# A change to a kernel

A Trainium2 kernel in Tile for eight cores. Each change is traced through the code before it is run; then its result is given, and at the end why.

## The inputs

From the reference program:

~~~python
kernel_name = 'mk_seq_preln_d1_jaxref_r4_dba53b'
~~~

The reference program's inputs, by name, type and shape, before any split over the cores:

~~~text
L0_attn_hidden_states: bfloat16 [8, 1024, 256]
L0_attn_cos: bfloat16 [256, 16]
L0_attn_sin: bfloat16 [256, 16]
L0_attn_wq: bfloat16 [256, 256]
L0_attn_bq: bfloat16 [256]
L0_attn_wk: bfloat16 [256, 256]
L0_attn_wv: bfloat16 [256, 256]
L0_attn_bv: bfloat16 [256]
L0_attn_wo: bfloat16 [256, 256]
L0_attn_bo: bfloat16 [256]
L0_ffn_gate_w: bfloat16 [16, 256]
L0_ffn_Wg: bfloat16 [16, 512, 256]
L0_ffn_Wu: bfloat16 [16, 512, 256]
L0_ffn_Wd: bfloat16 [16, 256, 512]
L0_ffn_Ws_g: bfloat16 [512, 256]
L0_ffn_Ws_u: bfloat16 [512, 256]
L0_ffn_Ws_d: bfloat16 [256, 512]
~~~

## The kernel

This version passes the check below. Parts that the changes do not touch are left out, as marked.

~~~python
from concourse import mybir
import concourse.bass as bass
from concourse.replica_groups import get_cc_xor_peer_info
BF = mybir.dt.bfloat16
F32 = mybir.dt.float32
I32 = mybir.dt.int32
AF = mybir.ActivationFunctionType
OP = mybir.AluOpType
AX = mybir.AxisListType
PSUM = bass.MemoryType.PSUM
ALL = [list(range(8))]
EPS = 1e-5
NT = 8
NE = 16
ENGS = (mybir.EngineType.PE, mybir.EngineType.Activation, mybir.EngineType.DVE, mybir.EngineType.Pool, mybir.EngineType.SP)
CAP = 128
ND = 6
NF = 6
SAFE = 60.0
SEARCH = 5
def input_shard_spec():
    return {"L0_attn_hidden_states": (("core_a", "core_b", "hbm"), None, None)}
def kernel(tc, ins, outs):
    nc = tc.nc
    x_in = ins["L0_attn_hidden_states"]
    wtp_ = tc.tile_pool(name="wtp", bufs=1)
    wtp = wtp_.__enter__()
    const = tc.tile_pool(name="const", bufs=1)
    cp = const.__enter__()
    dram_ = tc.tile_pool(name="dram", bufs=1, space=bass.MemoryType.DRAM)
    dram = dram_.__enter__()
    atc_ = tc.tile_pool(name="atc", bufs=1)
    ac = atc_.__enter__()
    nc.scalar.preload_act_table_set("natural_log_exp_and_others")
    x_sb = ac.tile([128, NT, 256], BF, name="x_sb")
    xr = x_in[0].rearrange("(t p) d -> p t d", p=128)
    wraw = {nm: ac.tile([128, 2, 256], BF, name=f"{nm}_sb") for nm in ("wv", "wo")}
    uS = cp.tile([128, 4, 512], BF, name="uS")
    for i, nm in enumerate(("wk", "wq")):
        wraw[nm] = uS[:, i, :].rearrange("p (k n) -> p k n", k=2)
    def load_w(eng, nm):
        eng.dma_start(wraw[nm][:], ins["L0_attn_" + nm][:, :].rearrange("(k p) n -> p k n", p=128))
    brow = ac.tile([1, 256], BF, name="brow")
    cs_sb = ac.tile([128, 2, 2, 16], BF, name="cs_sb")
    bv_bc = ac.tile([128, 256], BF, name="bv_bc")
    bo_row = ac.tile([1, 256], BF, name="bo_row")
    gw_sb = ac.tile([16, 256], BF, name="gw_sb")
# ... lines 48 to 59 left out
    bo_col = ac.tile([128, 2], BF, name="bo_col")
    nc.sync.dma_start(bo_col[:], ins["L0_attn_bo"][:].rearrange("(k p) -> p k", p=128))
    bo_bc = ac.tile([128, 2, 128], BF, name="bo_bc")
    nc.sync.dma_start(gw_sb[:], ins["L0_ffn_gate_w"][:, :])
    idf = cp.tile([128, 128], F32, name="idf")
# ... lines 65 to 67 left out
    idb = cp.tile([128, 128], BF, name="idb")
    nc.gpsimd.tensor_copy(idb[:], idf[:])
    epsb = cp.tile([128, 1], F32, name="epsb")
    nc.vector.memset(epsb[:], EPS)
    one1 = ac.tile([1, 1], BF, name="one1")
    nc.vector.memset(one1[:], 1.0)
    gS = cp.tile([128, 4, 512], BF, name="gS")
    nc.vector.memset(gS[:, 0, :], 0.0)
    wpad = {}
    for nm in ("wk", "wq"):
        wpad[nm] = ac.tile([128, 2, 16, 32], BF, name=f"{nm}_pad")
        nc.vector.memset(wpad[nm][:], 0.0)
    bpad = ac.tile([1, 20, 32], BF, name="bpad")
    nc.gpsimd.memset(bpad[:], 0.0)
    nc.gpsimd.memset(bpad[:, 16:20, 16:17], 1.0)
    vA = ac.tile([128, NT, 16, 32], BF, name="vA")
    nc.gpsimd.memset(vA[:, :, :, 16:32], 0.0)
    nc.gpsimd.memset(vA[:, :, :, 16:17], 1.0)
    csp = ac.tile([128, 2, 2, 4, 32], BF, name="csp")
    rot = ac.tile([128, 4, 32], BF, name="rot")
    blk4 = ac.tile([128, 4], BF, name="blk4")
# ... lines 89 to 105 left out
    wTg = wtp.tile([128, 2, 17, 512], BF, name="wTg", offset=0)
    wTu = wtp.tile([128, 2, 17, 512], BF, name="wTu", offset=2 * 17 * 1024)
    wTd = wtp.tile([128, 4, 17, 256], BF, name="wTd", offset=4 * 17 * 1024)
    x1 = cp.tile([128, NT, 256], F32, name="x1")
    h2x = cp.tile([128, NT, 288], BF, name="h2x")
    hd = dram.tile([1024, 288], BF, name="hd")
    acc = [dram.tile([1024, 256], F32, name=f"acc{a}") for a in range(2)]
    se = cp.tile([128, 1024], F32, name="se")
    rmh = cp.tile([128, 2], F32, name="rmh")
    h2T = cp.tile([128, 2, 1024], BF, name="h2T")
    gwT = cp.tile([128, 2, 16], BF, name="gwT")
    st = cp.tile([128, NT, 16], F32, name="stk")
    def load_weights(names, e0, n):
        wg, wu, wd = names
        for dst, src in ((wTg, wg), (wTu, wu)):
            for k in range(2):
                nc.sync.dma_start(dst[:, k, e0:e0 + n, :].rearrange("p e f -> p (e f)"), src[:, k * 128:(k + 1) * 128], transpose=True)
        for k in range(4):
            nc.sync.dma_start(wTd[:, k, e0:e0 + n, :].rearrange("p e f -> p (e f)"), wd[:, k * 128:(k + 1) * 128], transpose=True)
    def layernorm(pool, src, t0, n, tag, rstd=True):
        st_ = pool.tile([128, n, 6], F32, name=f"st_{tag}", tag=f"st{n}")
        mv = pool.tile([128, n, 2], F32, name=f"mv_{tag}", tag=f"mv{n}")
        for i in range(n):
            nc.vector.bn_stats(st_[:, i, :], src[:, t0 + i, :])
        for i in range(n):
            nc.vector.bn_aggr(mv[:, i, :], st_[:, i, :])
        rs = pool.tile([128, n], F32, name=f"rs_{tag}", tag=f"rs{n}")
        if rstd:
            ln_rstd(mv, rs)
        return mv, rs
    def ln_rstd(mv, rs):
        nc.scalar.activation(rs[:], mv[:, :, 1], AF.Ln, bias=epsb[:])
        nc.scalar.activation(rs[:], rs[:], AF.Exp, scale=-0.5)
    tri = cp.tile([128, 128], BF, name="tri")
    onesb = cp.tile([128, 128], BF, name="onesb")
    slotc = cp.tile([128, 1], F32, name="slotc")
    grp = cp.tile([128, 8, 16], BF, name="grp")
    nslotc = cp.tile([128, 1], F32, name="nslotc")
    jp = cp.tile([128, 2], F32, name="jp")
    nc.gpsimd.memset(onesb[:], 1.0)
    def routing_consts():
# ... lines 147 to 149 left out
        sl_i = ac.tile([128, 1], I32, name="sl_i")
# ... lines 151 to 153 left out
        grp1 = ac.tile([128, 16], F32, name="grp1")
        nc.vector.tensor_reduce(grp1[:], idf[:].rearrange("p (j e) -> p e j", e=16), AX.X, OP.add)
        nc.gpsimd.tensor_copy(grp[:], grp1[:].unsqueeze(1).broadcast_to([128, 8, 16]))
        jw_i = ac.tile([128, 8, 16], I32, name="jw_i")
        nc.gpsimd.iota(jw_i[:], pattern=[[1, 8], [0, 16]], base=1, channel_multiplier=0)
        jw = ac.tile([128, 128], F32, name="jw")
# ... lines 160 to 163 left out
    with tc.tile_pool(name="att", bufs=1) as ap_, tc.tile_pool(name="pp", bufs=4) as ppool, \
            tc.tile_pool(name="wk", bufs=2) as wk, tc.tile_pool(name="wk1", bufs=1) as wk1, \
            tc.tile_pool(name="sc", bufs=2, space=PSUM) as scp, \
            tc.tile_pool(name="avp", bufs=1, space=PSUM) as avp, \
            tc.tile_pool(name="misc", bufs=1, space=PSUM) as mp:
        def misc(dt=F32):
            return mp.tile([128, 512 if dt == F32 else 1024], dt, name="m_f" if dt == F32 else "m_b", tag="m")
        xn = ap_.tile([128, NT, 256], BF, name="xn")
        xT = ap_.tile([128, 2, 1024], BF, name="xT")
        qT = [ap_.tile([128, 1024], BF, name=f"qT{g}") for g in range(4)]
        kT = [ap_.tile([128, 1024], BF, name=f"kT{g}") for g in range(4)]
        bcol = ap_.tile([128, 2, 4], F32, name="bcol")
        csT = ap_.tile([128, 2, 256], BF, name="csT")
        nmax = ap_.tile([128, 2, 4, 4], F32, name="nmax")
        flag = ap_.tile([1, 1], I32, name="flag")
        att = xn
        def ln1(hf, ln):
            mv, rs = ln
            for i in range(4):
                t = hf * 4 + i
                (nc.gpsimd if i == 3 else nc.vector).tensor_scalar(xn[:, t, :], x_sb[:, t, :], mv[:, i, 0:1], rs[:, i:i + 1],
                                        op0=OP.subtract, op1=OP.mult)
        def ln1_tr(hf, first=False):
            tp = misc(BF)
            for k in range(2):
                for i in range(4):
                    nc.tensor.transpose(tp[:, k * 512 + i * 128:k * 512 + (i + 1) * 128], xn[:, hf * 4 + i, k * 128:(k + 1) * 128], idb[:])
            if first:
                for k in range(2):
                    nc.scalar.copy(xT[:, k, hf * 512:(hf + 1) * 512], tp[:, k * 512:(k + 1) * 512])
            else:
                nc.vector.tensor_copy(xT[:, :, hf * 512:(hf + 1) * 512], tp[:].rearrange("p (k n) -> p k n", k=2))
        def proj_mm(ps, nm, g, hf):
            for k in range(2):
                nc.tensor.matmul(ps, lhsT=wpad[nm][:, k, 4 * g:4 * g + 4, :].rearrange("p h d -> p (h d)"),
                                 rhs=xT[:, k, hf * 512:(hf + 1) * 512], start=(k == 0), stop=(k == 1))
        def proj(g, a, hf):
            dst, nm = ((qT[g], "wq"), (kT[g], "wk"))[a]
            ps = misc()
            proj_mm(ps[:], nm, g, hf)
            nc.vector.tensor_scalar(dst[:, hf * 512:(hf + 1) * 512], ps[:], bcol[:, a, g:g + 1], None, op0=OP.add)
        def cs_tr():
            mb = misc(BF)
            for a in range(2):
                for t in range(2):
                    nc.tensor.transpose(mb[:, a * 256 + t * 128:a * 256 + t * 128 + 128],
                                        csp[:, a, t].rearrange("p h d -> p (h d)"), idb[:])
            nc.vector.tensor_copy(csT[:].rearrange("p a n -> p (a n)"), mb[:, 0:512])
        def rope(g, a):
            dst = (qT, kT)[a][g]
            ps = misc()
            nc.tensor.matmul(ps[:, 0:256], lhsT=rot[:].rearrange("p h d -> p (h d)"), rhs=dst[:, 768:1024], start=True, stop=True)
            t1 = wk1.tile([128, 256], BF, name="t1", tag="t1")
            t2 = wk1.tile([128, 256], BF, name="t2", tag="t2")
            nc.vector.tensor_tensor(t2[:], ps[:, 0:256], csT[:, 1, :], op=OP.mult)
            nc.vector.tensor_tensor(t1[:], dst[:, 768:1024], csT[:, 0, :], op=OP.mult)
            nc.vector.tensor_tensor(dst[:, 768:1024], t1[:], t2[:], op=OP.add)
        def vproj(t0):
            ps = misc()
            for i in range(2):
                for k in range(2):
                    nc.tensor.matmul(ps[:, i * 256:(i + 1) * 256], lhsT=xT[:, k, (t0 + i) * 128:(t0 + i + 1) * 128], rhs=wraw["wv"][:, k, :],
                                     start=(k == 0), stop=(k == 1))
            nc.vector.tensor_tensor(vA[:, t0:t0 + 2, :, 0:16], ps[:].rearrange("p (t h d) -> p t h d", t=2, d=16),
                                    bv_bc[:].rearrange("p (h d) -> p h d", d=16).unsqueeze(1).broadcast_to([128, 2, 16, 16]), op=OP.add)
        sgw = ap_.tile([128, 16], F32, name="sgw")
        xg = ap_.tile([128, NT, 16], F32, name="xg")
        wog = ap_.tile([128, 2, 3, 16], BF, name="wog")
        tmp = {}
        def gate_prep():
            mb = misc(BF)
            for k in range(2):
                nc.tensor.transpose(mb[:, k * 16:k * 16 + 16], gw_sb[:, k * 128:(k + 1) * 128], idb[0:16, 0:16])
            nc.vector.tensor_copy(gwT[:].rearrange("p k e -> p (k e)"), mb[:, 0:32])
        def wo_tr():
            mb = misc(BF)
            for c in range(2):
                for k in range(2):
                    nc.tensor.transpose(mb[:, k * 256 + c * 128:k * 256 + (c + 1) * 128], wraw["wo"][:, c, k * 128:(k + 1) * 128], idb[:])
            woT = tmp["woT"] = wk.tile([128, 2, 256], BF, name="woT", tag="osb")
            nc.vector.tensor_copy(woT[:].rearrange("p k n -> p (k n)"), mb[:, 0:512])
        def wo_gate():
            ps = misc()
            for c in range(2):
                for k in range(2):
                    nc.tensor.matmul(ps[:, c * 16:(c + 1) * 16], lhsT=tmp["woT"][:, k, c * 128:(c + 1) * 128], rhs=gwT[:, k, :],
                                     start=(k == 0), stop=(k == 1))
            for k in range(2):
                nc.tensor.matmul(ps[:, 32:48], lhsT=onesb[:], rhs=gwT[:, k, :], start=(k == 0), stop=(k == 1))
            nc.vector.tensor_copy(sgw[:], ps[:, 32:48])
            r = wk.tile([128, 2, 16], F32, name="wr", tag="wr")
# ... lines 255 to 259 left out
        def x_tr(hf):
            mb = misc(BF)
            for k in range(2):
                for i in range(4):
                    nc.tensor.transpose(mb[:, k * 512 + i * 128:k * 512 + (i + 1) * 128], x_sb[:, hf * 4 + i, k * 128:(k + 1) * 128], idb[:])
            xr_ = tmp["x", hf] = wk.tile([128, 2, 512], BF, name="xr_", tag="sq")
            nc.vector.tensor_copy(xr_[:].rearrange("p k n -> p (k n)"), mb[:])
        def x_gate(hf):
            ps = misc()
            for i in range(4):
                n = 0
                for l in (tmp["x", hf][:, :, i * 128:(i + 1) * 128], bo_bc[:]):
                    for k in range(2):
                        nc.tensor.matmul(ps[:, i * 16:(i + 1) * 16], lhsT=l[:, k, :], rhs=gwT[:, k, :], start=(n == 0), stop=(n == 3))
                        n += 1
            nc.vector.tensor_copy(xg[:, hf * 4:hf * 4 + 4, :].rearrange("p t e -> p (t e)"), ps[:, 0:64])
        sqs = {}
        def square(g, a):
            sq = wk.tile([128, 1024], BF, name="sq", tag="sq")
            src = (qT, kT)[a][g]
            nc.gpsimd.tensor_tensor(sq[:], src[:], src[:], op=OP.mult)
            sqs[(g, a)] = sq
        def norms(g, a):
            sq = sqs.pop((g, a))
            ps = misc()
            for t in range(8):
                nc.tensor.matmul(ps[:, t * 4:t * 4 + 4], lhsT=sq[:, t * 128:(t + 1) * 128], rhs=blk4[:], start=True, stop=True)
            nc.vector.tensor_reduce(nmax[:, a, g, :], ps[:, 0:32].rearrange("p (t h) -> p h t", h=4), AX.X, OP.max)
        fl = {}
        def set_flag_a():
            ps = misc()
            for a in range(2):
                nc.tensor.transpose(ps[0:16, a * 128:(a + 1) * 128], nmax[:, a].rearrange("p g h -> p (g h)"), idf[:])
            n2 = wk1.tile([16, 2], F32, name="n2", tag="n2")
            nc.vector.tensor_reduce(n2[:], ps[0:16, 0:256].rearrange("p (a n) -> p a n", a=2), AX.X, OP.max)
            pr = wk1.tile([16, 1], F32, name="pr", tag="pr")
            nc.vector.tensor_tensor(pr[:], n2[:, 0:1], n2[:, 1:2], op=OP.mult)
            un = wk1.tile([16, 1], BF, name="un", tag="un")
            nc.vector.tensor_scalar(un[:], pr[:], (4.0 * SAFE) ** 2, None, op0=OP.is_le)
            fl["un"] = un
        def set_flag_b():
            ps2 = misc()
            nc.tensor.matmul(ps2[0:1, 0:1], lhsT=fl["un"][:], rhs=one16[:], start=True, stop=True)
            nc.vector.tensor_copy(flag[:], ps2[0:1, 0:1])
        one16 = ap_.tile([16, 1], BF, name="one16")
        nc.gpsimd.memset(one16[:], 1.0)
        one128 = ap_.tile([1, 128], BF, name="one128")
        nc.gpsimd.memset(one128[:], 1.0)
        def soft(qh, lgp, mv, rs):
            t0 = qh * 4
            u = wk.tile([128, 4, 16], F32, name="u", tag="u")
            nc.vector.tensor_tensor(u[:], lgp, xg[:, t0:t0 + 4, :], op=OP.add)
            ms = wk.tile([128, 4, 16], F32, name="ms", tag="ms")
            nc.vector.tensor_tensor(ms[:], mv[:, :, 0:1].broadcast_to([128, 4, 16]), sgw[:].unsqueeze(1).broadcast_to([128, 4, 16]), op=OP.mult)
            nc.vector.tensor_tensor(u[:], u[:], ms[:], op=OP.subtract)
            nc.vector.tensor_tensor(u[:], u[:], rs[:].unsqueeze(2).broadcast_to([128, 4, 16]), op=OP.mult)
            mx = wk.tile([128, 4, 1], F32, name="mx", tag="mx")
            nc.vector.tensor_reduce(mx[:, :, 0], u[:], AX.X, OP.max)
            nc.vector.tensor_tensor(u[:], u[:], mx[:].broadcast_to([128, 4, 16]), op=OP.subtract)
            nc.scalar.activation(u[:], u[:], AF.Exp)
            sm = wk.tile([128, 4, 1], F32, name="sm", tag="sm")
            nc.vector.tensor_reduce(sm[:, :, 0], u[:], AX.X, OP.add)
            nc.vector.reciprocal(sm[:], sm[:])
            nc.vector.tensor_tensor(st[:, t0:t0 + 4, :], u[:], sm[:].broadcast_to([128, 4, 16]), op=OP.mult)
        def score_cols(qh):
            sth = st[:, qh * 4:qh * 4 + 4, :]
            hi = h2x[:, qh * 4:qh * 4 + 4, 256:272]
            nc.gpsimd.tensor_copy(hi, sth)
            nc.gpsimd.tensor_tensor(h2x[:, qh * 4:qh * 4 + 4, 272:288], sth, hi, op=OP.subtract)
        def se_half(qh, ps, eng):
            st8 = wk.tile([128, 4, 8, 16], F32, name="st8", tag="sq")
            nc.vector.tensor_copy(st8[:], st[:, qh * 4:qh * 4 + 4, :].unsqueeze(2).broadcast_to([128, 4, 8, 16]))
            for i in range(4):
                nc.tensor.transpose(ps[:, i * 128:(i + 1) * 128], st8[:, i].rearrange("p j e -> p (j e)"), idf[:])
            eng(se[:, qh * 512:(qh + 1) * 512], ps)
            nc.vector.tensor_reduce(rmh[:, qh:qh + 1], se[:, qh * 512:(qh + 1) * 512], AX.X, OP.max)
        def route_mm(lgp, aT):
            for i in range(4):
                n = 0
                for k in range(2):
                    for j in range(3):
                        nc.tensor.matmul(lgp[:, i, :], lhsT=aT[:, k, i * 128:(i + 1) * 128], rhs=wog[:, k, j, :], start=(n == 0), stop=(n == 5))
                        n += 1
        def store_h2(qh):
            nc.sync.dma_start(hd[qh * 512:(qh + 1) * 512, :].rearrange("(t p) d -> p t d", p=128), h2x[:, qh * 4:qh * 4 + 4, :])
        def post0():
            tl = {}
            def a_tr():
                aT = tl["aT"] = wk1.tile([128, 2, 512], BF, name="aT", tag="aT")
                mb = misc(BF)
                for i in range(4):
                    for k in range(2):
                        nc.tensor.transpose(mb[:, k * 512 + i * 128:k * 512 + i * 128 + 128], att[:, i, k * 128:(k + 1) * 128], idb[:])
                nc.vector.tensor_copy(aT[:].rearrange("p k n -> p (k n)"), mb[:])
            def wo(i2):
                ps = misc()
                for i in range(2):
                    tt = i2 * 2 + i
                    o = ps[:, i * 256:(i + 1) * 256]
                    for k in range(2):
                        nc.tensor.matmul(o, lhsT=tl["aT"][:, k, tt * 128:(tt + 1) * 128], rhs=wraw["wo"][:, k, :], start=(k == 0), stop=False)
                    nc.tensor.matmul(o, lhsT=one128[:], rhs=bo_row[:], start=False, stop=True)
                t0 = i2 * 2
                nc.vector.tensor_tensor(x1[:, t0:t0 + 2, :].rearrange("p t d -> p (t d)"), ps[:],
                                        x_sb[:, t0:t0 + 2, :].rearrange("p t d -> p (t d)"), op=OP.add)
            def ln2():
                tl["ln"] = layernorm(wk, x1, 0, 4, "b0")
            def norm():
                mv, rs = tl["ln"]
                for i in range(4):
                    nc.vector.tensor_scalar(h2x[:, i, 0:256], x1[:, i, :], mv[:, i, 0:1], rs[:, i:i + 1], op0=OP.subtract, op1=OP.mult)
            def route():
                ps = misc()
                lgp = ps[:, 0:64].rearrange("p (t e) -> p t e", e=16)
                route_mm(lgp, tl["aT"])
                soft(0, lgp, *tl["ln"])
                score_cols(0)
            def h_tr():
                mb = misc(BF)
                for i in range(4):
                    for k in range(2):
                        nc.tensor.transpose(mb[:, k * 512 + i * 128:k * 512 + i * 128 + 128], h2x[:, i, k * 128:(k + 1) * 128], idb[:])
                nc.vector.tensor_copy(h2T[:, :, 0:512], mb[:].rearrange("p (k n) -> p k n", k=2))
            def scores():
                ps = misc()
                se_half(0, ps[:], nc.vector.tensor_copy)
                store_h2(0)
            return [a_tr, lambda: wo(0), lambda: wo(1), ln2, norm, h_tr, route, scores]
        def post1(a_part):
            ws, aT, atb = a_part
            nc.vector.tensor_copy(aT[:, 1, :], atb)
            for i in range(4):
                nc.tensor.matmul(ws[:, i // 2, (i % 2) * 256:(i % 2) * 256 + 256], lhsT=aT[:, 1, i * 128:(i + 1) * 128], rhs=wraw["wo"][:, 1, :],
                                 start=False, stop=True, skip_group_check=True)
            lgt = avp.tile([128, 512], F32, name="lgt", tag="av")
            lgp = lgt[:, 0:64].rearrange("p (t e) -> p t e", e=16)
            route_mm(lgp, aT)
            xps = ws[:, 0:2, :].rearrange("p b (t d) -> p (b t) d", t=2)
            mv, rs = layernorm(wk, xps, 0, 4, "b1")
            soft(1, lgp, mv, rs)
            sps = misc()
            se_half(1, sps[:], nc.scalar.copy)
            nmr = wk.tile([128, 4], F32, name="nmr", tag="nmr")
            nc.vector.scalar_tensor_tensor(nmr[:], mv[:, :, 0], -1.0, rs[:], op0=OP.mult, op1=OP.mult)
            for i in range(4):
                nc.scalar.activation(h2x[:, 4 + i, 0:256], xps[:, i, :], AF.Identity, scale=rs[:, i:i + 1], bias=nmr[:, i:i + 1])
            score_cols(1)
            store_h2(1)
            nc.scalar.copy(x1[:, 4:8, :].rearrange("p (b t) d -> p b (t d)", b=2), ws[:, 0:2, :])
            mb = misc(BF)
            for k in range(2):
                for i in range(4):
                    nc.tensor.transpose(mb[:, k * 512 + i * 128:k * 512 + i * 128 + 128], h2x[:, 4 + i, k * 128:(k + 1) * 128], idb[:])
            nc.vector.tensor_copy(h2T[:, :, 512:1024], mb[:].rearrange("p (k n) -> p k n", k=2))
        def shared_gu(j, ft):
            ps = misc()
            for k in range(2):
                nc.tensor.matmul(ps[:], lhsT=(wTg, wTu)[j][:, k, 0, ft * 128:ft * 128 + 128], rhs=h2T[:, k, 0:512],
                                 start=(k == 0), stop=(k == 1))
            nc.vector.tensor_copy((gS, uS)[j][:, ft, :], ps[:])
        tails = []
        def attention(side):
            tiles = [(qh, g, kt, h) for qh in range(2) for g in range(4) for kt in range(8) for h in range(4)]
            queue = []
            cur = {}
            held = []
            def av_step(n):
                while n and queue:
                    (qh, g, kt, h), p, i = queue.pop(0)
                    n -= 1
                    if kt == 0 and h == 0:
                        cur[0] = avp.tile([128, 512], F32, name="av", tag="av")
                    o = cur[0]
                    nc.tensor.matmul(o[h * 32:(h + 1) * 32, :], lhsT=vA[:, kt, 4 * g + h, :], rhs=p[:, i, :],
                                     start=(kt == 0), stop=(kt == 7))
                    if kt == 7 and h == 3:
                        osb = wk.tile([128, 512], BF, name="osb", tag="osb")
                        nc.vector.tensor_copy(osb[:], o[:])
                        tails.append(lambda: finish(qh, g, osb))
                        break
            def finish(qh, g, osb):
                tr = misc(BF)
                for q in range(4):
                    nc.tensor.transpose(tr[:, q * 128:(q + 1) * 128], osb[:, q * 128:(q + 1) * 128], idb[:])
                v = tr[:, 0:512].rearrange("p (q h d) -> p q h d", q=4, h=4)
                rc = wk.tile([128, 4, 4, 1], F32, name="rc", tag="rc")
                nc.vector.reciprocal(rc[:], v[:, :, :, 16:17])
                nc.vector.tensor_tensor(att[:, qh * 4:qh * 4 + 4, g * 64:(g + 1) * 64].rearrange("p q (h d) -> p q h d", d=16),
                                        v[:, :, :, 0:16], rc[:].broadcast_to([128, 4, 4, 16]), op=OP.mult)
            n3 = (len(tiles) + 2) // 3
            for T in range(n3):
                part = tiles[3 * T:3 * T + 3]
                fs = side.get(T, ())
                s = scp.tile([128, 3, 512], F32, name="s", tag="s")
                if not fs or any(getattr(f, "light", False) for f in fs):
                    nc.tensor.matmul(s[:, 0, :], lhsT=idb[:], rhs=xT[:, 0, 0:512], start=True, stop=True)
                for i, (qh, g, kt, h) in enumerate(part):
                    nc.tensor.matmul(s[:, i, :], lhsT=kT[g][h * 32:h * 32 + 32, kt * 128:(kt + 1) * 128],
                                     rhs=qT[g][h * 32:h * 32 + 32, qh * 512:(qh + 1) * 512], start=True, stop=True)
                p = ppool.tile([128, 3, 512], BF, name="p", tag="p")
                n = len(part)
                nc.scalar.activation(p[:, 0:n, :], s[:, 0:n, :], AF.Exp, scale=0.25)
                new = [(x, p, i) for i, x in enumerate(part)]
                av_step(4)
                queue.extend(held)
                held = new
                for f in fs:
                    f()
                if tails and T % 32 not in (1, 2):
                    tails.pop(0)()
            av_step(9)
            ws = scp.tile([128, 3, 512], F32, name="s", tag="s")
            for b in range(2):
                nc.tensor.matmul(ws[:, b, :], lhsT=idb[:], rhs=x_sb[:, 4 + 2 * b:6 + 2 * b, :].rearrange("p t d -> p (t d)"),
                                 start=True, stop=False, skip_group_check=True)
                nc.tensor.matmul(ws[:, b, :].rearrange("p (t d) -> p t d", t=2), lhsT=one128[:], rhs=bo_row[:].unsqueeze(1).broadcast_to([1, 2, 256]),
                                 start=False, stop=False, skip_group_check=True)
            aT = wk1.tile([128, 2, 512], BF, name="aT", tag="aT")
            mb = misc(BF)
            for i in range(4):
                nc.tensor.transpose(mb[:, i * 128:(i + 1) * 128], att[:, 4 + i, 0:128], idb[:])
            nc.vector.tensor_copy(aT[:, 0, :], mb[:, 0:512])
            queue.extend(held)
            av_step(9)
            for i in range(4):
                nc.tensor.matmul(ws[:, i // 2, (i % 2) * 256:(i % 2) * 256 + 256], lhsT=aT[:, 0, i * 128:(i + 1) * 128], rhs=wraw["wo"][:, 0, :],
                                 start=False, stop=False, skip_group_check=True)
            while tails:
                tails.pop(0)()
            wb = scp.tile([128, 3, 1024], BF, name="sb", tag="s")
            for i in range(4):
                nc.tensor.transpose(wb[:, 2, i * 128:(i + 1) * 128], att[:, 4 + i, 128:256], idb[:])
            return ws, aT, wb[:, 2, 0:512]
        def light(f):
            def g():
                f()
            g.light = True
            return g
        def first_pass(side):
            at = (48, 50, 51, 53, 57, 59, 61, 63)
            for t, f, li in zip(at, post0(), (0, 0, 0, 1, 1, 0, 1, 1)):
                side.setdefault(t, []).append(light(f) if li else f)
            t = 64
            for ft in range(4):
                for j in range(2):
                    side.setdefault(t, []).append(lambda j=j, ft=ft: shared_gu(j, ft))
                    t += 2
            return attention(side)
        zer = wk.tile([128, 256], F32, name="zer", tag="sq")
        nc.gpsimd.memset(zer[:], 0.0)
        for a in acc:
            nc.sync.dma_start(a[:].rearrange("(t p) d -> p t d", p=128), zer[:].unsqueeze(1).broadcast_to([128, NT, 256]))
        load_weights((ins["L0_ffn_Ws_g"][:, :], ins["L0_ffn_Ws_u"][:, :], ins["L0_ffn_Ws_d"][:, :]), 0, 1)
        wflat = [ins["L0_ffn_" + nm][:, :, :].rearrange("e f d -> (e f) d") for nm in ("Wg", "Wu", "Wd")]
        for i in range(4):
            load_weights((wflat[0][i * 2048:(i + 1) * 2048, :], wflat[1][i * 2048:(i + 1) * 2048, :], wflat[2][i * 1024:(i + 1) * 1024, :]), 1 + 4 * i, 4)
        with tc.manual_schedule(engines={mybir.EngineType.PE, mybir.EngineType.DVE}):
            ps0 = scp.tile([128, 3, 512], F32, name="s", tag="s")
            m = ps0[:, 2, :]
            for i in range(13):
                wps = misc()
                nc.tensor.matmul(wps[:], lhsT=gS[:, 0, 0:128], rhs=gS[:, 0, :], start=True, stop=True)
            nc.gpsimd.tensor_copy(bpad[:, 0:16, 0:16], brow[:].rearrange("p (h d) -> p h d", d=16))
            for nm in ("wk", "wq"):
                nc.gpsimd.tensor_copy(wpad[nm][:, :, :, 0:16], wraw[nm][:].rearrange("p k (h d) -> p k h d", d=16))
            ln1(0, layernorm(wk, x_sb, 0, 4, "a0"))
            ln_b = layernorm(wk, x_sb, 4, 4, "a1", False)
            for a in range(2):
                for g in range(4):
                    nc.tensor.matmul(m[:, a * 4 + g:a * 4 + g + 1], lhsT=bpad[:, (16 if a else 4 * g):(20 if a else 4 * g + 4), :].rearrange("p h d -> p (h d)"),
                                     rhs=one1[:], start=True, stop=True)
            nc.scalar.copy(bcol[:].rearrange("p a g -> p (a g)"), m[:, 0:8])
            ln1_tr(0, True)
            ln_rstd(*ln_b)
            proj_mm(ps0[:, 0, :], "wk", 0, 0)
            proj_mm(ps0[:, 1, :], "wq", 0, 0)
            nc.vector.tensor_scalar(kT[0][:, 0:512], ps0[:, 0, :], bcol[:, 1, 0:1], None, op0=OP.add)
            nc.scalar.activation(qT[0][:, 0:512], ps0[:, 1, :], AF.Identity, bias=bcol[:, 0, 0:1])
            ln1(1, ln_b)
            late_consts()
            Q, K = 0, 1
            plan = [lambda: vproj(0), lambda: vproj(2), lambda: ln1_tr(1), lambda: proj(0, K, 1), cs_tr, lambda: vproj(4),
# ... lines 542 to 545 left out
                    lambda: rope(1, Q), lambda: proj(3, Q, 1), lambda: rope(2, Q), gate_prep, lambda: rope(3, Q)]
            side0 = {t: [f] for t, f in enumerate(plan)}
            def at(t, f):
                side0.setdefault(t, []).append(f)
            seq = [(g, K) for g in range(4)] + [(g, Q) for g in range(4)]
            for (g, a), ts, tn in zip(seq, (12, 18, 29, 30, 32, 34, 36, 37), (29, 30, 32, 34, 36, 37, 39, 41)):
                at(tn, light(lambda g=g, a=a: norms(g, a)))
                at(ts, lambda g=g, a=a: square(g, a))
            def load_flag():
                tmp["safe"] = nc.values_load(flag[0:1, 0:1], min_val=0, max_val=16, engines=ENGS)
            for t, f in {31: wo_tr, 33: light(wo_gate), 43: light(set_flag_a), 45: light(set_flag_b), 56: light(load_flag),
                         42: lambda: x_tr(0), 44: light(lambda: x_gate(0)), 52: lambda: x_tr(1), 55: light(lambda: x_gate(1)), 66: light(routing_consts)}.items():
                at(t, f)
            part = first_pass(side0)
        post1(part)
        with tc.If(tmp["safe"] < 16):
            for g in range(4):
                for qt in range(8):
                    aug = wk.tile([128, 4, 32], BF, name="aug", tag="aug")
                    nc.vector.memset(aug[:], 0.0)
                    for h in range(4):
                        s = scp.tile([128, 3, 512], F32, name="s", tag="s")
                        for kh in range(2):
                            nc.tensor.matmul(s[:, kh, :], lhsT=qT[g][h * 32:h * 32 + 32, qt * 128:(qt + 1) * 128],
                                             rhs=kT[g][h * 32:h * 32 + 32, kh * 512:(kh + 1) * 512], start=True, stop=True)
                        rmx = wk.tile([128, 1], F32, name="rmx", tag="rmx")
                        nc.vector.tensor_reduce(rmx[:], s[:, 0:2, :].rearrange("p a n -> p (a n)"), AX.X, OP.max)
                        nc.vector.tensor_scalar(aug[:, h, 16:17], rmx[:], -1.0, None, op0=OP.mult)
                    mb = misc(BF)
                    nc.tensor.transpose(mb[:, 0:128], aug[:].rearrange("p h d -> p (h d)"), idb[:])
                    nc.vector.tensor_tensor(qT[g][:, qt * 128:(qt + 1) * 128], qT[g][:, qt * 128:(qt + 1) * 128], mb[:, 0:128], op=OP.add)
            post1(first_pass({}))
    atc_.__exit__(None, None, None)
    with tc.tile_pool(name="moe", bufs=1) as mo, tc.tile_pool(name="mw", bufs=2) as mw, \
            tc.tile_pool(name="gat", bufs=5) as gat, \
            tc.tile_pool(name="psA", bufs=2, space=PSUM) as pa, \
            tc.tile_pool(name="psB", bufs=1, space=PSUM) as pb:
        rm = mo.tile([128, 1], F32, name="rm")
        nc.vector.tensor_tensor(rm[:], rmh[:, 0:1], rmh[:, 1:2], op=OP.max)
        stepw = mo.tile([128, SEARCH], F32, name="stepw")
        for i in range(SEARCH):
            nc.vector.tensor_scalar(stepw[:, i:i + 1], rm[:], 1.001 * 17.0 ** -(i + 1), None, op0=OP.mult)
        lo = mo.tile([128, 1], F32, name="lo0")
        nc.vector.memset(lo[:], 0.0)
        junk = mo.tile([128, 1024], BF, name="junk")
        junk2 = mo.tile([128, 1024], BF, name="junk2")
        x2 = x1
        hS = mo.tile([128, 2, 4, 512], BF, name="hS")
        gps, ups = {}, {}
        def shared_h0(ft):
            gg = mw.tile([128, 512], BF, name="ggs", tag="gg")
            nc.scalar.activation(gg[:], gS[:, ft, :], AF.Gelu)
            nc.gpsimd.tensor_tensor(hS[:, 0, ft, :], gg[:], uS[:, ft, :], op=OP.mult)
        def shared_mm(ft):
            gps[ft] = pa.tile([128, 512], F32, name="gp", tag="gp")
            ups[ft] = pa.tile([128, 512], F32, name="up", tag="up")
            for dst, w in ((gps[ft], wTg), (ups[ft], wTu)):
                for k in range(2):
                    nc.tensor.matmul(dst[:], lhsT=w[:, k, 0, ft * 128:ft * 128 + 128], rhs=h2T[:, k, 512:1024], start=(k == 0), stop=(k == 1))
        def shared_h1(ft):
            gg = mw.tile([128, 512], BF, name="ggs", tag="gg")
            nc.scalar.activation(gg[:], gps[ft][:], AF.Gelu)
            uu = mw.tile([128, 512], BF, name="uu", tag="uu")
            nc.scalar.copy(uu[:], ups[ft][:])
            nc.gpsimd.tensor_tensor(hS[:, 1, ft, :], gg[:], uu[:], op=OP.mult)
        downs = {}
        def shared_down(t):
            downs[t] = pb.tile([128, 256], F32, name="dp", tag="dp")
            for fk in range(4):
                nc.tensor.matmul(downs[t][:], lhsT=hS[:, t // 4, fk, (t % 4) * 128:(t % 4) * 128 + 128], rhs=wTd[:, fk, 0, :], start=(fk == 0), stop=(fk == 3))
        def shared_add(t):
            nc.vector.tensor_tensor(x2[:, t, :], downs[t][:], x1[:, t, :], op=OP.add)
        with tc.manual_schedule(engines={mybir.EngineType.PE, mybir.EngineType.DVE, mybir.EngineType.Activation}):
            shared_mm(0)
            for i in range(SEARCH):
                nthr = mw.tile([128, 1], F32, name="nthr", tag="nthr")
                nc.vector.scalar_tensor_tensor(nthr[:], jp[:, 1:2], stepw[:, i:i + 1], lo[:], op0=OP.mult, op1=OP.subtract)
                thr = mw.tile([128, 1], F32, name="thr", tag="thr")
                nc.vector.scalar_tensor_tensor(thr[:], jp[:, 0:1], stepw[:, i:i + 1], lo[:], op0=OP.mult, op1=OP.add)
                sgn = mw.tile([128, 1], F32, name="sgn", tag="sgn")
                nc.scalar.activation(junk2[:], se[:], AF.Sign, bias=nthr[:], accum_out=sgn[:])
                cnt = mw.tile([128, 1], F32, name="cnt", tag="cnt")
                nc.vector.tensor_scalar(junk[:], se[:], thr[:], None, op0=OP.is_ge, op1=OP.add, accum_out=cnt[:])
                ind = mw.tile([128, 2], BF, name="ind", tag="ind")
                nc.vector.tensor_scalar(ind[:, 0:1], sgn[:], 2.0 * CAP - 1025.5, None, op0=OP.is_ge)
                nc.vector.tensor_scalar(ind[:, 1:2], cnt[:], CAP - 0.5, None, op0=OP.is_ge)
                nn = pb.tile([128, 1], F32, name="nn", tag="sp")
                for k in range(2):
# ... lines 634 to 636 left out
                lo2 = mw.tile([128, 1], F32, name="lo2", tag="lo2")
                nc.vector.scalar_tensor_tensor(lo2[:], nn[:], stepw[:, i:i + 1], lo[:], op0=OP.mult, op1=OP.add)
                lo = lo2
                if i < 2:
                    shared_h0(2 * i)
                    shared_h0(2 * i + 1)
                else:
                    shared_h1(i - 2)
                if i == 0:
# ... lines 646 to 650 left out
            tb = mo.tile([16, 128], F32, name="tb")
            nc.vector.tensor_copy(tb[:], lo[0:16, :].broadcast_to([16, 128]))
            tps = pb.tile([128, 16], F32, name="tps", tag="sp")
# ... lines 654 to 657 left out
            mask = mo.tile([128, NT, 16], BF, name="mask")
            nc.vector.tensor_tensor(mask[:], st[:], tps[:].unsqueeze(1).broadcast_to([128, NT, 16]), op=OP.is_ge)
            csm = pa.tile([128, NT, 16], F32, name="csm", tag="x")
            nc.tensor.matmul(csm[:].rearrange("p t e -> p (t e)"), lhsT=tri[:], rhs=mask[:].rearrange("p t e -> p (t e)"),
                             start=True, stop=False, skip_group_check=True)
            for t in range(NT - 1):
                nc.tensor.matmul(csm[:, t + 1:, :], lhsT=onesb[:], rhs=mask[:, t:t + 1, :].broadcast_to([128, NT - 1 - t, 16]),
                                 start=False, stop=(t == NT - 2), skip_group_check=True)
            v = mo.tile([128, 16, NT], BF, name="v")
            nc.vector.scalar_tensor_tensor(v[:].rearrange("p e t -> p t e"), mask[:], -0.5, csm[:], op0=OP.mult, op1=OP.add)
        def ffn_gu(e, xk):
            hT = mw.tile([128, 4, 128], BF, name="hT", tag="hT")
            gp = pa.tile([128, 4, 128], F32, name="gp", tag="gp")
            up = pa.tile([128, 4, 128], F32, name="up", tag="up")
            for ft in range(4):
                for dst, w in ((gp, wTg), (up, wTu)):
                    for k in range(2):
                        nc.tensor.matmul(dst[:, ft, :], lhsT=w[:, k, e, ft * 128:ft * 128 + 128], rhs=xk[:, k, :], start=(k == 0), stop=(k == 1))
            gg = mw.tile([128, 4, 128], BF, name="gg", tag="gg")
            nc.scalar.activation(gg[:], gp[:], AF.Gelu)
            nc.vector.tensor_tensor(hT[:], gg[:], up[:], op=OP.mult)
            return hT
        selT = mo.tile([128, NE - ND, 1024], BF, name="selT")
        eo = mo.tile([128, NE - ND, 256], BF, name="eo")
        gx, vb, idx = {}, {}, {}
        def gather(e):
            gx[e] = gat.tile([128, 288], BF, name="gx", tag="gx")
            nc.gpsimd.indirect_dma_start(out=gx[e][:], out_offset=None, in_=hd[:, :], in_offset=bass.IndirectOffsetOnAxis(ap=idx[e][:, 0:1], axis=0))
        def fetch_pe(e):
            a = pa.tile([128, 512], F32, name="va", tag="gp") if e < 4 else pb.tile([128, 512], F32, name="va2", tag="sp")
            b = pa.tile([128, 512], F32, name="vb2", tag="up" if e < 4 else "x")
# ... lines 689 to 691 left out
            cn = gat.tile([128, 2], F32, name="cn2", tag="cn2")
            nc.scalar.activation(junk2[:, 0:512], b[:], AF.Sign, bias=nslotc[:], accum_out=cn[:, 1:2])
            nc.vector.tensor_scalar(junk[:, 0:512], a[:], slotc[:], None, op0=OP.is_lt, op1=OP.add, accum_out=cn[:, 0:1])
            idx[e] = mo.tile([128, 1], I32, name=f"idx{e}")
# ... lines 696 to 698 left out
        def fetch(e):
            vb[e] = gat.tile([128, 1024], BF, name="vb", tag="vb")
            nc.sync.dma_start(vb[e][:], vd[e].rearrange("t p -> (t p)").partition_broadcast(128))
            cn = gat.tile([128, 1], F32, name="cn", tag="cn")
            nc.vector.tensor_scalar(junk[:], vb[e][:], slotc[:], None, op0=OP.is_lt, op1=OP.add, accum_out=cn[:])
            idx[e] = mo.tile([128, 1], I32, name=f"idx{e}")
            nc.scalar.copy(idx[e][:], cn[:])
            gather(e)
        xks, wcs, hTs = {}, {}, {}
        def prep(e):
            xp = pa.tile([128, 2, 128], BF, name="xp", tag="x")
            for k in range(2):
                nc.tensor.transpose(xp[:, k, :], gx[e][:, k * 128:(k + 1) * 128], idb[:])
            xks[e] = mw.tile([128, 2, 128], BF, name="xk", tag="xk")
            nc.scalar.copy(xks[e][:], xp[:])
            wcs[e] = gat.tile([128, 1], F32, name="wc", tag="wc")
            nc.vector.tensor_tensor(wcs[e][:], gx[e][:, 256 + e:257 + e], gx[e][:, 272 + e:273 + e], op=OP.add)
        def gate_up(e):
            hTs[e] = ffn_gu(e + 1, xks[e])
        def down(e):
            ps = pb.tile([128, 256], F32, name="dp", tag="dp")
            for fk in range(4):
                nc.tensor.matmul(ps[:], lhsT=hTs[e][:, fk, :], rhs=wTd[:, fk, e + 1, :], start=(fk == 0), stop=(fk == 3))
            if e < ND:
                er = gat.tile([128, 256], F32, name="er", tag="er")
                nc.scalar.activation(er[:], ps[:], AF.Copy, scale=wcs[e][:])
                nc.gpsimd.indirect_dma_start(out=acc[e % 2][:, :], out_offset=bass.IndirectOffsetOnAxis(ap=idx[e][:, 0:1], axis=0),
                                             in_=er[:], in_offset=None, compute_op=OP.add)
            else:
                nc.scalar.activation(eo[:, e - ND, :], ps[:], AF.Copy, scale=wcs[e][:])
                nc.vector.tensor_scalar(selT[:, e - ND, :], vb[e][:], slotc[:], None, op0=OP.is_equal)
        def collect():
            for a in acc:
                nc.gpsimd.dma_start(x2[:], a[:].rearrange("(t p) d -> p t d", p=128), accum_op=OP.add)
# ... lines 733 to 735 left out
        vp = pb.tile([128, 128], BF, name="vp", tag="sp")
        nc.tensor.transpose(vp[:], v[:].rearrange("p e t -> p (e t)"), idb[:])
        vT = mo.tile([128, 128], BF, name="vT")
        nc.vector.tensor_copy(vT[:], vp[:])
        vd = dram.tile([16, 8, 128], BF, name="vd")
# ... lines 741 to 745 left out
        with tc.manual_schedule(engines={mybir.EngineType.PE}):
# ... lines 747 to 762 left out
        y = [mo.tile([128, 256], BF, name=f"y{t}") for t in range(NT)]
        for t in range(NT):
            ps = pa.tile([128, 256], F32, name="yp", tag="x")
# ... lines 766 to 768 left out
        every = [wtp.tile([128, 8, 256], BF, name=f"every{t}", offset=t * 4096) for t in range(NT)]
# ... lines 770 to 789 left out
~~~

## The check

Each version is built for the chip and then run in the instruction-level simulator with its race detector on. The run must end, and the outputs must be finite and agree with the reference within bounds. A version can fail by a data race, a semaphore race, a deadlock, NaN or inf, wrong values, a read of memory that it has not written, or a refusal by the build. The simulator fills memory that was never written with NaN and refuses most reads of bytes that still belong to an earlier tile. Tile gives a tile its slot at its first write; tiles of one tag take their slots in the order in which the code first writes them, while other ready work may be reordered; a deadlock over slots is found when the kernel is built.

## Change 1, to the kernel above

~~~diff
--- before.py
+++ after.py
@@ -300,7 +300,7 @@
         def set_flag_b():
             ps2 = misc()
             nc.tensor.matmul(ps2[0:1, 0:1], lhsT=fl["un"][:], rhs=one16[:], start=True, stop=True)
-            nc.vector.tensor_copy(flag[:], ps2[0:1, 0:1])
+            nc.vector.tensor_scalar(flag[:], ps2[0:1, 0:1], 15.5, None, op0=OP.is_ge)
         one16 = ap_.tile([16, 1], BF, name="one16")
         nc.gpsimd.memset(one16[:], 1.0)
         one128 = ap_.tile([1, 128], BF, name="one128")
@@ -552,29 +552,32 @@
                 at(tn, light(lambda g=g, a=a: norms(g, a)))
                 at(ts, lambda g=g, a=a: square(g, a))
             def load_flag():
-                tmp["safe"] = nc.values_load(flag[0:1, 0:1], min_val=0, max_val=16, engines=ENGS)
+                tmp["safe"] = nc.values_load(flag[0:1, 0:1], min_val=0, max_val=1, engines=ENGS)
+                tc.switch_hint({e: tmp["safe"] for e in ENGS}, n=2, label="guard")
             for t, f in {31: wo_tr, 33: light(wo_gate), 43: light(set_flag_a), 45: light(set_flag_b), 56: light(load_flag),
                          42: lambda: x_tr(0), 44: light(lambda: x_gate(0)), 52: lambda: x_tr(1), 55: light(lambda: x_gate(1)), 66: light(routing_consts)}.items():
                 at(t, f)
             part = first_pass(side0)
-        post1(part)
-        with tc.If(tmp["safe"] < 16):
-            for g in range(4):
-                for qt in range(8):
-                    aug = wk.tile([128, 4, 32], BF, name="aug", tag="aug")
-                    nc.vector.memset(aug[:], 0.0)
-                    for h in range(4):
-                        s = scp.tile([128, 3, 512], F32, name="s", tag="s")
-                        for kh in range(2):
-                            nc.tensor.matmul(s[:, kh, :], lhsT=qT[g][h * 32:h * 32 + 32, qt * 128:(qt + 1) * 128],
-                                             rhs=kT[g][h * 32:h * 32 + 32, kh * 512:(kh + 1) * 512], start=True, stop=True)
-                        rmx = wk.tile([128, 1], F32, name="rmx", tag="rmx")
-                        nc.vector.tensor_reduce(rmx[:], s[:, 0:2, :].rearrange("p a n -> p (a n)"), AX.X, OP.max)
-                        nc.vector.tensor_scalar(aug[:, h, 16:17], rmx[:], -1.0, None, op0=OP.mult)
-                    mb = misc(BF)
-                    nc.tensor.transpose(mb[:, 0:128], aug[:].rearrange("p h d -> p (h d)"), idb[:])
-                    nc.vector.tensor_tensor(qT[g][:, qt * 128:(qt + 1) * 128], qT[g][:, qt * 128:(qt + 1) * 128], mb[:, 0:128], op=OP.add)
-            post1(first_pass({}))
+        for safe in tc.Switch(tmp["safe"], 2, hint="guard"):
+            if safe:
+                post1(part)
+            else:
+                for g in range(4):
+                    for qt in range(8):
+                        aug = wk.tile([128, 4, 32], BF, name="aug", tag="aug")
+                        nc.vector.memset(aug[:], 0.0)
+                        for h in range(4):
+                            s = scp.tile([128, 3, 512], F32, name="s", tag="s")
+                            for kh in range(2):
+                                nc.tensor.matmul(s[:, kh, :], lhsT=qT[g][h * 32:h * 32 + 32, qt * 128:(qt + 1) * 128],
+                                                 rhs=kT[g][h * 32:h * 32 + 32, kh * 512:(kh + 1) * 512], start=True, stop=True)
+                            rmx = wk.tile([128, 1], F32, name="rmx", tag="rmx")
+                            nc.vector.tensor_reduce(rmx[:], s[:, 0:2, :].rearrange("p a n -> p (a n)"), AX.X, OP.max)
+                            nc.vector.tensor_scalar(aug[:, h, 16:17], rmx[:], -1.0, None, op0=OP.mult)
+                        mb = misc(BF)
+                        nc.tensor.transpose(mb[:, 0:128], aug[:].rearrange("p h d -> p (h d)"), idb[:])
+                        nc.vector.tensor_tensor(qT[g][:, qt * 128:(qt + 1) * 128], qT[g][:, qt * 128:(qt + 1) * 128], mb[:, 0:128], op=OP.add)
+                post1(first_pass({}))
     atc_.__exit__(None, None, None)
     with tc.tile_pool(name="moe", bufs=1) as mo, tc.tile_pool(name="mw", bufs=2) as mw, \
             tc.tile_pool(name="gat", bufs=5) as gat, \
~~~

### Trace

1. The diff, hunk by hunk.
 - `set_flag_b`: a PSUM-to-SBUF copy into `flag` (I32, [1,1]) becomes `tensor_scalar(..., 15.5, None, op0=OP.is_ge)`. It touches `ps2` (tag "m") and `flag`.
 - `load_flag`: `max_val` goes from 16 to 1, and `tc.switch_hint` is added for every engine in `ENGS`.
 - Tail of the attention block: the unconditional `post1(part)` and `tc.If(tmp["safe"] < 16)` become `for safe in tc.Switch(tmp["safe"], 2, hint="guard")`. `post1(part)` is the nonzero case and the recompute is the zero case. Tags touched include "s" (scp, 2 slots), "av", "m", "aT" (wk1, 1 slot), "aug", "rmx" and post1's temporaries.

2. The flag value. `un` is [16,1] holding 0 or 1 in bf16, and `one16` is sixteen ones. The matmul `lhsT=fl["un"][:], rhs=one16[:]` gives the number of safe heads, exact in fp32, from 0 to 16. With all heads safe, 16 >= 15.5 gives 1; with 15 it gives 0. The old test `< 16` selected the recompute for 15 and below, so the two agree: 1 means safe.

3. Legality of the new operand. It is a VectorE read of one PSUM tensor with an immediate and an SBUF output. The Trainium skill's PSUM page allows VectorE at most one tensor input from PSUM, and here there is one. The output dtype is I32, as the old copy's was, and 1.0 and 0.0 convert exactly. The write precedes the load: `set_flag_b` sits at T=45 and `load_flag` at T=56. This hunk closes.

4. `load_flag`. `tmp["safe"]` is written before the hint line reads it, and the range 0 to 1 matches step 2. `switch_hint` at T=56 names the label "guard", and the Switch uses the same label. How the hint is emitted inside `manual_schedule` is not printed. No fault is derived from it.

5. Which Python value meets which case. `tc.Switch(tmp["safe"], 2, ...)` iterates over two cases, and the loop variable is tested with `if safe:`. If the cases come as 0 then 1, the code traced first is the `else` body (recompute), and `post1(part)` is traced second. At run time value 1 would execute post1 alone, so the routing of values is right. The trace order, however, matters for tile slots. Question: what does `part` hold while case 0 is traced?

6. What `part` holds. `attention` returns `ws, aT, wb[:, 2, 0:512]`.
 - `n3 = (256 + 2) // 3 = 86`, so the first pass writes 86 tiles `s`, preceded by `ps0` of the same tag.
 - T=0 takes the slot after `ps0`; the middle trip T=43 reuses the slot of T=41 once that tile's Exp has read it; T=85 has one part (tile 255).
 - Then `ws = scp.tile([128, 3, 512], F32, name="s", tag="s")` and `wb = scp.tile([128, 3, 1024], BF, name="sb", tag="s")` follow. Both are 6144 bytes per partition, three banks.
 - The tag has `bufs=2`, so `ws` and `wb` take the two slots once the last two score tiles are read.
 PSUM totals 2*3 + 1 ("av") + 1 ("m") = 8 banks, so no ninth bank exists.

7. When these are released. Remaining accessors of `wb`: `nc.vector.tensor_copy(aT[:, 1, :], atb)`, inside `post1`. Remaining accessors of `ws`: the last `wo` matmuls with `stop=True`, `layernorm(wk, xps, ...)`, the Identity activations and `nc.scalar.copy(x1[:, 4:8, :]..., ws[:, 0:2, :])`, all inside `post1`. Remaining accessors of `aT`: the copy, `route_mm` and the same matmuls. A release depends on all of a tile's accessors. Before the change, every one of them came ahead of the `tc.If`, so all three were free when the recompute began.

8. Tracing case 0 now, g=0, qt=0, h=0. `aug` has its own tag. Next is `s = scp.tile([128, 3, 512], F32, name="s", tag="s")`, first written by `nc.tensor.matmul(s[:, kh, :], ...)`. It needs a slot of "s". One is held by `ws`, the other by `wb`. Both wait for accessors in `post1(part)`, which is traced in case 1, after this code. Could the scheduler run case 1's instructions first? A conditional's contents are scheduled as a discrete unit, so instructions of one case do not move ahead into another. The first score tile of case 0 therefore has no slot, and the tiles holding the slots cannot be released until later code. That is a cycle over slots.

9. Question: might the builder count releases per case and treat `ws` as dead on the case 0 path? On that path nothing reads `ws` again, so it would be sound at run time. But the printed code gives no release, and the tile's accessors are collected over the code as traced. If slots were nonetheless handed over, the second case's reads would be of tiles whose slots were rewritten in the trace by case 0. The build would then need state kept per case. Nothing printed shows that; a builder with branch-local allocation state is what a pass would depend on.

10. A second instance of the same cycle. The recompute calls `first_pass({})`, whose `attention` writes `aT = wk1.tile([128, 2, 512], BF, name="aT", tag="aT")` with `bufs=1`. The old `aT` is still held for `post1(part)`. Even with "s" resolved, "aT" meets it again.

11. The opposite order. If Switch yields 1 first, `post1(part)` is traced first, all three are released in that case, and case 0 then finds slots as before. What case 0 itself uses is unaltered: `qT`, `kT`, `vA`, `x_sb`, `xT` and `bo_row` are all still allocated. `att` (that is, `xn`) is rewritten by `finish`. The index order 0, 1 is the natural one for a two-way Switch that is iterated by index.

12. Data after the Switch. Both cases write `x1[:, 4:8]`, `h2x`, `h2T`, `se`, `rmh`, `st` and `hd` rows 512 to 1023. In case 0 `first_pass({})` also rewrites `x1[:, 0:4]` and the `gS`/`uS` contents through `post0` and `shared_gu`. So either case leaves everything the later code reads. The old code ran `post1` in both situations and reran it when unsafe; the new version runs it once in each. No missing write is found.

13. Weighing. The flag hunk and the load close. The riskiest change is moving the last consumers of `ws`, `wb` and `aT` into the second-traced case while the first-traced case allocates from the same full tags. Under 0-then-1 tracing this is met at build, before any value is computed, and it does not depend on timing. Doubt remains over how the Switch treats tiles that are live into it. The forecast is a slot deadlock found while building, with a pass possible only if the builder keeps slot state per case or traces case 1 first.

Verdict before the run: it deadlocks (chance of passing: 30 in 100).

### Result

The version deadlocked.

~~~text
concourse.bass_interp.DeadlockException: Deadlock detected!
Tile s_1848 (needed by I-1849, InstMatmult from kernel.py::572) is waiting for a slot of tag 's' (without tag= or offset=, a tile's tag is its name) of pool 'sc' (bufs=2); all of that tag's slots are held by s_1812, sb_1839.
Tile aug_1904 (needed by I-1905, InstMemset from kernel.py::568) is waiting for a slot of tag 'aug' (without tag= or offset=, a tile's tag is its name) of pool 'wk' (bufs=2); all of that tag's slots are held by aug_1846, aug_1875.
If the tiles on a line above must be live at the same time, raise bufs= for their tag or give some of them another tag.
Core 0, ins I-1850, InstMatmult from kernel.py::572 deadlocked waiting for instruction I-1849, InstMatmult from kernel.py::572 to start in instruction I-1850
Core 0, ins I-1852, InstTensorReduce from kernel.py::575 deadlocked waiting for instruction I-1850, InstMatmult from kernel.py::572 to complete in instruction I-1852
Core 0, ins I-1852, InstTensorReduce from kernel.py::575 deadlocked waiting for instruction I-1849, InstMatmult from kernel.py::572 to complete in instruction I-1852
Core 0, ins I-1853, InstTensorScalarPtr from kernel.py::576 deadlocked waiting for instruction I-1852, InstTensorReduce from kernel.py::575 to complete in instruction I-1853
Core 0, ins I-1855, InstMatmult from kernel.py::572 deadlocked waiting for instruction I-1849, InstMatmult from kernel.py::572 to start in instruction I-1855
Core 0, ins I-1858, InstTensorReduce from kernel.py::575 deadlocked waiting for 
~~~

## Trying a fix

Step 8 found this fault: s_1848 is the recompute's score tile at kernel.py::572, and s_1812 and sb_1839 are `ws` and `wb`, whose last readers are in the later arm. A repair must trace `post1(part)` first; inverting the flag does so and still runs `post1` once.

~~~diff
--- before.py
+++ after.py
@@ -301,5 +301,5 @@
             ps2 = misc()
             nc.tensor.matmul(ps2[0:1, 0:1], lhsT=fl["un"][:], rhs=one16[:], start=True, stop=True)
-            nc.vector.tensor_scalar(flag[:], ps2[0:1, 0:1], 15.5, None, op0=OP.is_ge)
+            nc.vector.tensor_scalar(flag[:], ps2[0:1, 0:1], 15.5, None, op0=OP.is_lt)
         one16 = ap_.tile([16, 1], BF, name="one16")
         nc.gpsimd.memset(one16[:], 1.0)
@@ -559,6 +559,6 @@
                 at(t, f)
             part = first_pass(side0)
-        for safe in tc.Switch(tmp["safe"], 2, hint="guard"):
-            if safe:
+        for unsafe in tc.Switch(tmp["safe"], 2, hint="guard"):
+            if not unsafe:
                 post1(part)
             else:
~~~

A count of 16 now gives 0 and selects `post1(part)`, traced first, so the last accessors of `ws`, `wb` and the old `aT` precede the recompute's tiles. A count of 15 or less gives 1. No tile or PSUM bank is added. The main risk is a Switch that starts each arm from the slots held before it, which would leave both "s" slots taken in the second arm. In-order slot handling seems more likely. Chance of passing: 77 in 100.

The patched version deadlocked.

~~~text
concourse.bass_interp.DeadlockException: Deadlock detected!
Tile s_1934 (needed by I-1935, InstMatmult from kernel.py::572) is waiting for a slot of tag 's' (without tag= or offset=, a tile's tag is its name) of pool 'sc' (bufs=2); all of that tag's slots are held by s_1812, sb_1839.
Tile aug_1990 (needed by I-1991, InstMemset from kernel.py::568) is waiting for a slot of tag 'aug' (without tag= or offset=, a tile's tag is its name) of pool 'wk' (bufs=2); all of that tag's slots are held by aug_1932, aug_1961.
If the tiles on a line above must be live at the same time, raise bufs= for their tag or give some of them another tag.
Core 0, ins I-1936, InstMatmult from kernel.py::572 deadlocked waiting for instruction I-1935, InstMatmult from kernel.py::572 to start in instruction I-1936
[cut]
~~~

### A second try, on top of the first

The first try's cause fell short: the recompute, now traced second, still stops at kernel.py::572, with s_1934 waiting for s_1812 and sb_1839. `ws` and `wb` were opened before the Switch and used in an arm, so their slots do not come free for the other arm, whichever comes first. `aT`, with one slot, crosses the Switch the same way. The quoted message is cut. The aug_1990 line follows from the blocked row maxima at 572. This repair puts every use of these three tiles before the Switch. The tail of `post1` (`score_cols(1)`, `store_h2(1)` and the `h2T` transposes) uses none of them, so it can become `publish1` and stay in each arm. The flag inversion gained nothing, so the change's own test returns.

~~~diff
--- before.py
+++ after.py
@@ -301,5 +301,5 @@
             ps2 = misc()
             nc.tensor.matmul(ps2[0:1, 0:1], lhsT=fl["un"][:], rhs=one16[:], start=True, stop=True)
-            nc.vector.tensor_scalar(flag[:], ps2[0:1, 0:1], 15.5, None, op0=OP.is_lt)
+            nc.vector.tensor_scalar(flag[:], ps2[0:1, 0:1], 15.5, None, op0=OP.is_ge)
         one16 = ap_.tile([16, 1], BF, name="one16")
         nc.gpsimd.memset(one16[:], 1.0)
@@ -404,7 +404,8 @@
             for i in range(4):
                 nc.scalar.activation(h2x[:, 4 + i, 0:256], xps[:, i, :], AF.Identity, scale=rs[:, i:i + 1], bias=nmr[:, i:i + 1])
+            nc.scalar.copy(x1[:, 4:8, :].rearrange("p (b t) d -> p b (t d)", b=2), ws[:, 0:2, :])
+        def publish1():
             score_cols(1)
             store_h2(1)
-            nc.scalar.copy(x1[:, 4:8, :].rearrange("p (b t) d -> p b (t d)", b=2), ws[:, 0:2, :])
             mb = misc(BF)
             for k in range(2):
@@ -559,7 +560,8 @@
                 at(t, f)
             part = first_pass(side0)
-        for unsafe in tc.Switch(tmp["safe"], 2, hint="guard"):
-            if not unsafe:
-                post1(part)
+        post1(part)
+        for safe in tc.Switch(tmp["safe"], 2, hint="guard"):
+            if safe:
+                publish1()
             else:
                 for g in range(4):
@@ -579,4 +581,5 @@
                         nc.vector.tensor_tensor(qT[g][:, qt * 128:(qt + 1) * 128], qT[g][:, qt * 128:(qt + 1) * 128], mb[:, 0:128], op=OP.add)
                 post1(first_pass({}))
+                publish1()
     atc_.__exit__(None, None, None)
     with tc.tile_pool(name="moe", bufs=1) as mo, tc.tile_pool(name="mw", bufs=2) as mw, \
~~~

All uses of `ws`, `wb`, the old `aT` and the `lgt` tile now precede the Switch, as before the change, so the recompute finds both "s" slots. `publish1` opens only its own "m" tile in an arm and otherwise uses tiles that no later tile displaces. No pool grows. The remaining risk is what the deadlock hid: the hint issued inside the manual schedule, and DMA waits after two arms that both write `hd`. Chance of passing: 82 in 100.

The patched version passed the check.

The pass confirms that the slots come free once the uses of `ws`, `wb` and `aT` precede the Switch; the patched version was not run on a chip. It cures the fault but gives up part of the change: an unsafe run does most of `post1` twice. No run tested `aT` alone. "must trace `post1(part)` first" named the wrong cure: tracing it first was not enough, as the first try's run showed. "row maxima at 572": 572 holds the matmuls, 575 the maxima.

## Why change 1 failed

The deciding rule is wider than trace order: a tile first written before a Switch and used inside one arm keeps its slot from the other arm, whichever arm is traced first. The first try's run bears this out. With `post1(part)` traced first, the recompute still stopped for the same two tiles.

That a tag's slots were all held comes from the messages, and their number from `bufs=2`. Before the change, `post1(part)` ran ahead of `tc.If`, so no accessor of the first pass's `ws`, `wb` or `aT` stood inside a conditional, and the recompute found their slots free. Moving that call into the `if safe:` arm took this away.

On a chip. The build stops while the instructions are being ordered, so no program exists and nothing reaches a chip.

The trace in hindsight. The forecast of a deadlock was right. Step 8 named the tiles and the slots, but its reason, that the consumers come later in the trace, was only part of it.

On the arm order, which step 5 left open, the runs agree with 0 before 1: the recompute's first tile numbers rose by 86 once `post1(part)` was placed in case 0. Step 11 expected the opposite order to free the slots, and step 13 named it as a way to pass; the first try's run refutes both. It also goes against step 5's remark that the trace order matters for tile slots: for these tiles neither order freed them. Step 9's doubt about slots freed per arm is settled for this case: they were not.

Step 10's `aT` cycle is not named in either message as printed. The patched version takes `aT` out of the arms together with the other two tiles, so no run tests it alone. The hint of step 4 passed the check in the patched version.

To carry over. When a call is moved into one arm of a Switch, list the tiles made before the Switch that it uses, and check whether the other arm asks for slots of the same tags; swapping the arms does not free them.
